# A change to a kernel

A Trainium2 kernel in raw Bass. Each change is traced through the code before it is run; then its result is given, and at the end why.

## The inputs

From the reference program:

~~~python
kernel_name = 'mk_conv_attn_hybrid_d2_conv_nchw384_bd3b13'
~~~

The reference program's inputs, by name, type and shape:

~~~text
x: float32 [8, 384, 32, 32]
L0_conv_norm_w: float32 [384]
L0_conv_in_proj_w: float32 [768, 384]
L0_conv_conv1d_w: float32 [384, 4]
L0_conv_conv1d_b: float32 [384]
L0_conv_x_proj_w: float32 [56, 384]
L0_conv_dt_proj_w: float32 [384, 24]
L0_conv_dt_proj_b: float32 [384]
L0_conv_A_log: float32 [384, 16]
L0_conv_D_param: float32 [384]
L0_conv_out_proj_w: float32 [384, 384]
L0_conv_scale_mod: float32 [1]
L0_conv_dw_w: float32 [384, 3, 3]
L0_conv_dw_b: float32 [384]
L0_conv_res_scale: float32 [1]
L1_attn_Wq: float32 [384, 384]
L1_attn_bq: float32 [384]
L1_attn_Wk: float32 [384, 384]
L1_attn_bk: float32 [384]
L1_attn_Wv: float32 [384, 384]
L1_attn_bv: float32 [384]
L1_attn_Wo: float32 [384, 384]
L1_attn_bo: float32 [384]
L1_ffn_c_fc_1: float32 [1536, 32]
L1_ffn_c_fc_2: float32 [1, 12]
L1_ffn_c_proj_1: float32 [32, 1536]
L1_ffn_c_proj_2: float32 [12, 1]
~~~

## The kernel

This version passes the check below. Parts that the changes do not touch are left out, as marked.

~~~python
from contextlib import ExitStack
import concourse.bass as bass
from concourse import mybir
F32 = mybir.dt.float32
BF16 = mybir.dt.bfloat16
ALU = mybir.AluOpType
ACT = mybir.ActivationFunctionType
AX = mybir.AxisListType.X
NB, C, HH, WW = 8, 384, 32, 32
L = HH * WW
KT = C // 128
HALF = L // 2
NS = 16
NTAP = 4
RANK = 24
NH, DH = 6, 64
QT = L // 128
FF = 1536
NF = FF // 128
KI = 32
WP = WW + 2
UP = L + 2 * (NTAP - 1)
ROWS = 2 * NS * KT
DROWS = NS * KT
VK = KT - 1
NG2 = 2 * NS
NHB = 5
YIN = 16 * 2 * NS
LAG = 2
(V_NW, V_CB, V_DTB, V_D, V_DWB, V_BQ, V_BK, V_BV, V_BO) = range(9)
V_CW, V_DW, V_A = 9, 13, 22
NV = V_A + NS
GROUPS = []
# ... lines 34 to 38 left out
FIRST = [min(n for n, grp in enumerate(GROUPS) if any(h == g[0] for g in grp)) for h in range(NH)]
LAST = [max(n for n, grp in enumerate(GROUPS) if any(h == g[0] for g in grp)) for h in range(NH)]
NG = len(GROUPS)
NPJ = 20
FGRP = 3
NFG = NF // FGRP
ITEMS = (
# ... lines 46 to 49 left out
    + [x for p in range(NG + 1) for x in (("scores", p, 0.9), ("values", p, 0.9))]
    + [("ctx_t", g, 0.4) for g in range(6)]
    + [("wo", t, 0.75) for t in range(6)]
    + [("ln_mean", 1, 0.8), ("ln_var", 1, 0.9), ("ln_scale", 1, 0.9), ("mlp_in", 0, 1.395)]
    + [x for c in range(2) for x in [("mlp", c * (NFG + 1) + q, 1.6 if q < NFG else 1.6) for q in range(NFG + 1)]
       + [("mlp_out", c, 0.7)]]
    + [("next_square", 0, 0.8), ("next_mean", 0, 1.0), ("next_norm", 0, 1.0)]
)
def slots():
    total = sum(w for _, _, w in ITEMS)
    out, at = [[] for _ in range(ROWS)], 0.0
    for kind, n, w in ITEMS:
        out[min(ROWS - 1, int(at * ROWS / total))].append((kind, n))
        at += w
    return out
SLOTS = slots()
NEXT = ("next_square", "next_mean", "next_norm")
CROWDED = [n for n in range(1, NG + 1) if any({("values", n - 1), ("scores", n)} <= set(row) for row in SLOTS)]
STEP = ("step_bc", "step_in", "step_log", "step_sum")
ALONE = [(kind, n) for kind, n, _ in ITEMS if kind not in NEXT + STEP]
def beside(r, layer1, more):
    return [(kind, n) for kind, n in SLOTS[r] if kind in STEP or layer1 and (more or kind not in NEXT)]
def hybrid_block(nc, x, chan, scal, k128, k32, w_in, w_x, w_dt, w_out, wq, wk, wv, wo, fc1, fc2, pr1, pr2, kept, bc_rows, out):
    with ExitStack() as ctx:
        def sb(name, shape, dt=F32):
            return ctx.enter_context(nc.sbuf_tensor(name, shape, dt))
        def sem(name):
            return ctx.enter_context(nc.semaphore(name))
        vec = sb("vec", [128, KT, NV])
# ... lines 79 to 87 left out
        k_w, o_w = w_ko, w_ko
        fc_bf = sb("fc_bf", [128, FF], BF16)
        mixed = sb("mixed", [128, C])
        dt_w = [mixed[32:32 + RANK, 0:C], mixed[96:96 + RANK, 0:C]]
        kout_w = mixed[64:64 + KI, 0:C]
        pr_w = sb("pr_w", [128, NF, KI])
        kin_w = sb("kin_w", [128, KT, 4 * KI])
# ... lines 95 to 97 left out
        delta = [sb("delta", [128, KT, L]), xres]
# ... lines 99 to 102 left out
        hb = [sb(f"hb{i}", [128, L]) for i in range(NHB)]
        b_row = [sb(f"b_row{i}", [128, L]) for i in range(2)]
        c_row = [sb(f"c_row{i}", [128, L]) for i in range(2)]
        narrow = sb("narrow", [128, L])
        dtr = [narrow[32:32 + RANK, :], narrow[96:96 + RANK, :]]
        rr = narrow[64:64 + KI, :]
        fc_raw, fc_part = (t[:, 0:2, :].rearrange("p k t -> p (k t)")[:, 0:FF] for t in (zs, y))
        early = du_f[:, 0, 0:256]
# ... lines 111 to 114 left out
        area2 = sb("area2", [128, KT * L])
# ... lines 116 to 118 left out
        def tiled(area):
            return area[:, 0:KT * L].rearrange("p (k t) -> p k t", k=KT)
# ... lines 121 to 126 left out
        soft = [[hb[0], hb[1], hb[2]], [tiled(area1)[:, k, :] for k in range(KT)]]
        uc = [uc_f, uc_b]
        du = [du_f, uc_b]
# ... lines 130 to 137 left out
        pBC = [ctx.enter_context(nc.psum_tensor(f"pBC{i}", [128, L], F32)) for i in range(2)]
        pW = ctx.enter_context(nc.psum_tensor("pW", [128, 4, HALF], F32))
# ... lines 140 to 142 left out
        dt_bank = [pBC[0], pBC[1], pS, pT, pS, pT]
        consts_in, prep_act, prep_dve, prep_pe, prep_pool, fc_split = (
            sem(n) for n in ("consts_in", "prep_act", "prep_dve", "prep_pe", "prep_pool", "fc_split"))
        x_in, xn_in, win_in, out_dma, kept_out, kept_in = (
            sem(n) for n in ("x_in", "xn_in", "win_in", "out_dma", "kept_out", "kept_in"))
# ... lines 148 to 150 left out
        dw_step, dwt_ready, dwp_step, sig_ready, loc_ready, xres_ready, cv_step, uc_ready = (
            sem(n) for n in ("dw_step", "dwt_ready", "dwp_step", "sig_ready", "loc_ready", "xres_ready",
                             "cv_step", "uc_ready"))
        xd_ready, xd_evac, yd_ready = (sem(n) for n in ("xd_ready", "xd_evac", "yd_ready"))
        dt_ready, relu_done, sp_abs, sp_exp, sp_ready, delta_ready, du_ready = (
            sem(n) for n in ("dt_ready", "relu_done", "sp_abs", "sp_exp", "sp_ready", "delta_ready", "du_ready"))
        da_ready, m1_done, scan_done, m2_done = (
            sem(n) for n in ("da_ready", "m1_done", "scan_done", "m2_done"))
        y_in = [sem(f"y_in{k}") for k in range(KT)]
# ... lines 160 to 164 left out
        yz_ready, op_ready, xa_ready = (sem(n) for n in ("yz_ready", "op_ready", "xa_ready"))
        ln_mean, ln_xc, ln_sq, ln_var, ln_log, ln_rs, ln_xn = (
            sem(n) for n in ("ln_mean", "ln_xc", "ln_sq", "ln_var", "ln_log", "ln_rs", "ln_xn"))
# ... lines 168 to 174 left out
        LOG_EXP = "natural_log_exp_and_others"
        def at(per, b, n):
            v = b * per + n
            return max(v, 0) if isinstance(v, int) else v
        def alone(b):
            return isinstance(b, int) and b == NB
        def scores_bank(b, n):
            return pBC[0] if alone(b) and n % 2 else pS
        def prob_bank(b, half):
            return pBC[1][:, half * HALF:(half + 1) * HALF] if alone(b) else pW[:, 2 + half, :]
        def out_bank(t):
            return pBC[t // 2][:, t % 2 * HALF:(t % 2 + 1) * HALF] if t < 4 else pW[:, t - 4, :]
        def latest(b):
            return min(b, NB - 1) if isinstance(b, int) else b
        def samples(eng, iteration):
            iteration(0, True, False, True)
            with eng.Fori(1, NB - 1) as b:
                iteration(b, True, True, True)
            iteration(NB - 1, True, True, False)
            iteration(NB, False, True, False)
        def rows():
            return [(r, r // DROWS, r % DROWS // KT, r % KT) for r in range(ROWS)]
        def flow(d, ap):
            return ap if d == 0 else ap[:, ::-1]
        block = ctx.enter_context(nc.Block())
        @block.sync
        def _(sp):
            def load_next(b):
                sp.dma_start(xnext, x[b].rearrange("(k p) t -> p k t", p=128)).then_inc(xn_in, 16)
# ... lines 204 to 217 left out
            def load_weight(dst, src, landed):
                sp.dma_start(dst[:, :, :], src.rearrange("(k p) e -> p k e", p=128)).then_inc(landed, 16)
# ... lines 220 to 222 left out
            def store_rows(b, d):
                sp.wait_ge(xd_evac, at(4, b, 2 * d + 2))
                sp.dma_start(bc_rows[d], bc_raw[d]).then_inc(bc_out[d], 16)
# ... lines 226 to 258 left out
            def iteration(b, layer0, layer1, more):
                if layer0:
                    sp.wait_ge(xa_ready, at(6, b, 0))
                    sp.dma_start(xres[:, :, :], x[b].rearrange("(k p) t -> p k t", p=128)).then_inc(x_in, 16)
                    store_rows(b, 0)
                    load_rows(b, 0)
                    load_rows(b, 1)
                    sp.wait_ge(xres_ready, at(3, b, 3))
                    sp.dma_start(kept.rearrange("(k p) t -> p k t", p=128), xres[:, :, :]).then_inc(kept_out, 16)
                    if more and not layer1:
                        sp.wait_ge(du_ready, at(6, b, 3))
                        load_next(b + 1)
                    store_rows(b, 1)
                    for g in range(2, NG2 + 2):
                        if g < NG2:
                            load_rows(b, g)
                        for r in range(KT * (g - 2), KT * (g - 1)):
                            for kind, n in beside(r, layer1, more):
                                beside_rows(kind, n, b, more)
                    sp.wait_ge(da_ready, at(ROWS, b, ROWS))
                    sp.wait_ge(kept_out, at(16, b, 16))
                    sp.dma_start(xres[:, :, :], kept.rearrange("(k p) t -> p k t", p=128)).then_inc(kept_in, 16)
                    sp.wait_ge(op_ready, at(6, b, 6))
                    load_weight(q_w, wq, q_in)
                else:
                    for kind, n in ALONE:
                        beside_rows(kind, n, b, more)
# ... lines 286 to 298 left out
        NCONST = 16 * 15
        @block.tensor
        def _(pe):
# ... lines 302 to 310 left out
            def project(bank, w, cols, src, toks, done):
                for k in range(KT):
                    mm = pe.matmul(bank, w[:, k, cols], src[:, k, toks], start=(k == 0), stop=(k == KT - 1))
                mm.then_inc(done, 1)
            def in_project(b, part):
# ... lines 316 to 319 left out
                for t in range(6 * part, 6 * part + 6):
                    m, c = t // 2, t % 2
                    if t % 6 >= 4:
                        pe.wait_ge(ip_evac, at(12, b, t - 3))
                    elif t >= 8:
                        pe.wait_ge(relu_done, at(6, b, 3))
                        pe.wait_ge(sp_abs, at(6, b, 3))
                    elif t >= 6:
                        pe.wait_ge(xd_evac, at(4, b, 2))
                    for k in range(KT):
                        mm = pe.matmul(pW[:, t % 4, :], ip_w[:, k, 128 * m:128 * m + 128],
# ... lines 331 to 333 left out
            def average(bank, src, toks, done):
                for k in range(KT):
                    mm = pe.matmul(bank, ones_c, src[:, k, toks], start=(k == 0), stop=(k == KT - 1))
                mm.then_inc(done, 1)
            def step_size(b, d, k):
                g = KT * d + k
                pe.wait_ge(xd_evac, at(4, b, (1, 1, 2, 4, 4, 4)[g]))
                if g < 3:
                    pe.wait_ge(xa_ready, at(6, b, 0))
                if g >= 4:
                    pe.wait_ge(relu_done, at(6, b, g - 1))
                    pe.wait_ge(sp_abs, at(6, b, g - 1))
                for c in range(2):
                    mm = pe.matmul(dt_bank[g][:, c * HALF:(c + 1) * HALF], dt_w[d][:, 128 * k:128 * k + 128],
                                   dtr[d][:, c * HALF:(c + 1) * HALF], start=True, stop=True)
                mm.then_inc(dt_ready, 1)
# ... lines 350 to 381 left out
            def item(kind, n, b):
# ... lines 383 to 385 left out
                elif kind == "ln_mean":
                    for c in range(2):
                        if n == 0:
                            pe.wait_ge(xa_ready, at(6, a, 6))
                            pe.wait_ge(relu_done, at(6, latest(b), 6))
                            pe.wait_ge(sp_abs, at(6, latest(b), 6))
                        else:
                            pe.wait_ge(wo_add, at(6, a, 6))
# ... lines 394 to 507 left out
            def iteration(b, layer0, layer1, more):
                if layer0:
                    if isinstance(b, int) and b == 0:
                        item("next_mean", 0, -1)
                        in_project(0, 0)
                    for d in range(2):
                        pe.wait_ge(ip_evac, at(12, b, 6 + 6 * d))
                        pe.wait_ge(uc_ready, at(6, b, 3 * d + 3))
                        for c in range(2):
                            for k in range(KT):
                                mm = pe.matmul(pW[0:56, 2 - 2 * d + c, :], xp_w[:, k, :],
                                               uc[d][:, k, c * HALF:(c + 1) * HALF], start=(k == 0), stop=(k == KT - 1))
                        mm.then_inc(xd_ready, 1)
                        if d == 0:
                            for k in range(KT):
                                step_size(b, 0, k)
                            in_project(b, 1)
                    for r, d, n, k in rows():
                        for kind, i in beside(r, layer1, more):
                            item(kind, i, b)
                    if more:
                        if not layer1:
                            item("next_mean", 0, b)
                        in_project(b + 1, 0)
                    for t in range(6):
                        m, c = t // 2, t % 2
                        if t == 0:
                            pe.wait_ge(yz_ready, at(3, b, 3))
                            pe.wait_ge(op_in, at(16, b, 16))
                            pe.wait_ge(x2_ready, at(2, b, 0))
                            if more:
                                pe.wait_ge(ip_evac, at(12, b + 1, 6))
                            pe.wait_ge(m2_done, at(ROWS, b, ROWS))
                        project(out_bank(t), op_w, slice(128 * m, 128 * m + 128), y,
                                slice(c * HALF, (c + 1) * HALF), op_ready)
                else:
                    for kind, i in ALONE:
                        item(kind, i, b)
            samples(pe, iteration)
        @block.scalar
        def _(act):
            act.wait_ge(consts_in, NCONST)
            act.wait_ge(prep_pool, 3)
            act.activation(vec[:, :, V_A:V_A + NS], vec[:, :, V_A:V_A + NS], ACT.Exp).then_inc(prep_act, 1)
            act.copy(ident_bf[:, :], ident)
            act.copy(causal_bf[:, :], early[:, 0:128]).then_inc(prep_act, 1)
            act.wait_ge(prep_dve, 1)
            def narrow_copies(b, d):
                act.wait_ge(xd_ready, at(2, b, d + 1))
                act.copy(dtr[d], pW[32:56, 2 - 2 * d:4 - 2 * d, :].rearrange("p b t -> p (b t)")).then_inc(xd_evac, 1)
                act.copy(bc_raw[d], pW[0:32, 2 - 2 * d:4 - 2 * d, :].rearrange("p b t -> p (b t)")).then_inc(xd_evac, 1)
            def soft_abs(b, d, k):
                if d == 0:
                    act.wait_ge(delta_ready, at(6, b, 0))
                else:
                    act.wait_ge(cv_step, at(24, b, 24))
                act.wait_ge(dt_ready, at(6, b, 3 * d + k + 1))
                act.activation(soft[d][k][:, :], dt_bank[KT * d + k][:, :], ACT.Abs,
                               bias=vec[:, k, V_DTB:V_DTB + 1]).then_inc(sp_abs, 1)
            def soft_exp(b, d, k):
                act.wait_ge(sp_abs, at(6, b, 3 * d + k + 1))
                act.activation(soft[d][k][:, :], soft[d][k][:, :], ACT.Exp, scale=-1.0).then_inc(sp_exp, 1)
            def soft_log(b, d, k):
                act.wait_ge(sp_exp, at(6, b, 3 * d + k + 1))
                act.activation(soft[d][k][:, :], soft[d][k][:, :], ACT.Ln, bias=1.0).then_inc(sp_ready, 1)
            def decay(b, r):
                d, k = r // DROWS, r % KT
                n = r % DROWS // KT
                act.wait_ge(m2_done, at(ROWS, b, r - 1))
                if r % DROWS < KT:
                    act.wait_ge(delta_ready, at(6, b, 3 * d + k + 1))
                act.activation(pBC[r % 2][:, :], delta[d][:, k, :], ACT.Exp,
                               scale=vec[:, k, V_A + n:V_A + n + 1]).then_inc(da_ready, 1)
            def tap(b, j):
# ... lines 582 to 590 left out
                act.activation(dst.rearrange("p (h w) -> p h w", w=WW), win, ACT.Identity,
                               bias=vec[:, VK, V_DWB:V_DWB + 1] if j == 0 else 0.0,
                               scale=vec[:, VK, V_DW + j:V_DW + j + 1]).then_inc(dwt_ready, 1)
            def silu_u(b, d):
                for k in range(KT):
                    act.wait_ge(cv_step, at(24, b, 12 * d + 9 + k + 1))
                    act.activation(uc[d][:, k, :], uc[d][:, k, :], ACT.Silu,
                                   bias=vec[:, k, V_CB:V_CB + 1]).then_inc(uc_ready, 1)
            def copy_u(b):
                for t in range(6):
                    m, c = t // 2, t % 2
                    act.wait_ge(ip_ready, at(12, b, t + 1))
                    act.wait_ge(pad_zero, at(6, b, 6))
                    act.copy(up[:, m, NTAP - 1 + c * HALF:NTAP - 1 + (c + 1) * HALF], pW[:, t % 4, :])\
                        .then_inc(ip_evac, 1)
                    if t >= 3:
                        tap(b, t - 3)
            def scale_ctx(b, g):
                a, st = b - 1, 2 * (g % 2)
                act.wait_ge(rinv_ready, at(NG, a, g + 1))
                act.wait_ge(pv_done, at(NG, a, g + 1))
                for t, (h, i, c0) in enumerate(GROUPS[g]):
                    cx = act.activation(ctxk[:, i, DH * h:DH * h + DH], pW[:, 3, DH * t:DH * t + DH], ACT.Identity,
                                        scale=stat[:, 2, st + t:st + t + 1])
                cx.then_inc(ctx_ready, 1)
            def pad_query(b, h):
                a, p0 = b - 1, DH * (h % 2)
                act.wait_ge(pad_o if h % 2 else pad_e, at(1, a, 1))
                act.wait_ge(pj_evac, at(NPJ, a, NPJ))
                if h >= 2:
                    act.wait_ge(s_ready, at(NG, a, LAST[h - 2] + 1))
                act.copy(q_pad[h % 2][p0:p0 + DH, :], qT[p0:p0 + DH, h // 2, :]).then_inc(qp_ready, 1)
            def item(kind, n, b, early):
# ... lines 624 to 626 left out
                elif kind == "step_in" and not early:
                    soft_abs(b, 1, n)
                    soft_exp(b, 1, n)
                    act.wait_ge(kept_out, at(16, b, 16))
                    act.activation(delta[1][:, n, :], dt_bank[KT + n][:, :], ACT.Relu,
                                   bias=vec[:, n, V_DTB:V_DTB + 1]).then_inc(relu_done, 1)
                elif kind == "step_log" and not early:
                    for k in range(KT):
                        soft_log(b, 1, k)
                elif kind == "ln_var" and early:
                    for c in range(2):
                        if n == 0:
                            act.wait_ge(du_ready, at(6, latest(b), 3))
                        act.wait_ge(ln_xc, at(4, a, 2 * n + c + 1))
                        toks = slice(c * HALF, (c + 1) * HALF)
# ... lines 642 to 732 left out
            def iteration(b, layer0, layer1, more):
                if layer0:
                    if isinstance(b, int) and b == 0:
                        act.preload_act_table_set(LOG_EXP)
                        item("next_square", 0, -1, True)
                        item("next_mean", 0, -1, False)
                        copy_u(0)
                    tap(b, 3)
                    tap(b, 4)
                    silu_u(b, 0)
                    tap(b, 5)
                    tap(b, 6)
                    narrow_copies(b, 0)
                    tap(b, 7)
                    tap(b, 8)
                    act.preload_act_table_set(LOG_EXP)
                    for k in range(KT):
                        soft_abs(b, 0, k)
                    for k in range(KT):
                        soft_exp(b, 0, k)
                    for k in range(KT):
                        soft_log(b, 0, k)
                    for k in range(KT):
                        if k < VK:
                            act.wait_ge(dw_step, at(9 * VK, b, 8 * VK + k + 1))
                        else:
                            act.wait_ge(dwp_step, at(8, b, 8))
                        act.activation(gate[:, k, :], gate[:, k, :], ACT.Sigmoid).then_inc(sig_ready, 1)
                    for t in range(6, 12):
                        m, c = t // 2 - 3, t % 2
                        act.wait_ge(ip_ready, at(12, b, t + 1))
                        act.wait_ge(yz_ready, at(3, b, 0))
                        act.activation(zs[:, m, c * HALF:(c + 1) * HALF], pW[:, t % 4, :], ACT.Silu)\
                            .then_inc(ip_evac, 1)
                    silu_u(b, 1)
                    act.preload_act_table_set(LOG_EXP)
                    decay(b, 0)
                    for r, d, n, k in rows():
                        for kind, i in beside(r, layer1, more):
                            item(kind, i, b, True)
                        if r + 1 < ROWS:
                            decay(b, r + 1)
                        for kind, i in beside(r, layer1, more):
                            item(kind, i, b, False)
                    if more:
                        if not layer1:
                            item("next_square", 0, b, True)
                            item("next_mean", 0, b, False)
                        copy_u(b + 1)
                else:
                    for kind, i in ALONE:
                        item(kind, i, b, True)
                        item(kind, i, b, False)
            samples(act, iteration)
        @block.vector
        def _(dve):
# ... lines 789 to 812 left out
            dve.tensor_copy(rs_col, small[:, 9:10])
            dve.tensor_tensor(g_col, small[:, 8:9], small[:, 9:10], ALU.mult).then_inc(prep_dve, 1)
            dve.wait_ge(prep_dve, 2)
            def relu(b, k):
                dve.wait_ge(sp_abs, at(6, b, k + 1))
                dve.wait_ge(da_ready, at(ROWS, b, 0))
                dve.tensor_scalar(delta[0][:, k, :], dt_bank[k][:, :], vec[:, k, V_DTB:V_DTB + 1], 0.0,
                                  ALU.add, ALU.max).then_inc(relu_done, 1)
            def soft_sum(b, d, k):
                dve.wait_ge(relu_done, at(6, b, 3 * d + k + 1))
                dve.wait_ge(sp_ready, at(6, b, 3 * d + k + 1))
                dve.tensor_tensor(delta[d][:, k, :], delta[d][:, k, :], soft[d][k][:, :], ALU.add)\
                   .then_inc(delta_ready, 1)
            def times_u(b, d, k):
                dve.wait_ge(delta_ready, at(6, b, 3 * d + k + 1))
                if d == 0:
                    dve.wait_ge(m1_done, at(ROWS, b, 0))
                    dve.wait_ge(xres_ready, at(3, b, 3))
                else:
                    dve.wait_ge(yd_ready, at(6, b, 6))
                dve.tensor_tensor(du[d][:, k, :], delta[d][:, k, :], uc[d][:, k, :], ALU.mult).then_inc(du_ready, 1)
            def depthwise(b, lo, hi):
                for step in range(lo, hi):
                    j, k = step // VK, step % VK
                    win = xnp[:, k, j // 3:j // 3 + HH, j % 3:j % 3 + WW]
                    acc = gate[:, k, :].rearrange("p (h w) -> p h w", w=WW)
                    w = vec[:, k, V_DW + j:V_DW + j + 1]
                    if j == 0:
                        dve.wait_ge(xn_ready, at(3, b, k + 1))
                        dve.tensor_scalar(acc, win, w, vec[:, k, V_DWB:V_DWB + 1], ALU.mult, ALU.add)\
                           .then_inc(dw_step, 1)
                    else:
                        dve.wait_ge(dw_step, at(9 * VK, b, step - VK + 1))
                        dve.scalar_tensor_tensor(out=acc, in0=win, scalar=w, in1=acc, op0=ALU.mult,
                                                 op1=ALU.add).then_inc(dw_step, 1)
            def finish(b, t):
                m, c = t // 2, t % 2
                toks = slice(c * HALF, (c + 1) * HALF)
                dve.wait_ge(op_ready, at(6, b, t + 1))
                dve.wait_ge(kept_in, at(16, b, 16))
                dve.wait_ge(out_dma, at(16, b, 0))
                dve.scalar_tensor_tensor(out=xa[:, m, toks], in0=out_bank(t), scalar=g_col,
                                         in1=xres[:, m, toks], op0=ALU.mult, op1=ALU.add).then_inc(xa_ready, 1)
            def causal(b, lo, hi):
                for step in range(lo, hi):
                    d, j, k = step // 12, step % 12 // KT, step % KT
                    off = j if d == 0 else 2 * (NTAP - 1) - j
                    src, w = up[:, k, off:off + L], vec[:, k, V_CW + j:V_CW + j + 1]
                    if j == 0:
                        dve.wait_ge(ip_evac, at(12, b, 2 * k + 2))
                        dve.wait_ge(xn_ready, at(3, b, 3))
                        dve.wait_ge(m1_done, at(ROWS, b, 0))
                        dve.tensor_scalar(uc[d][:, k, :], src, w, None, ALU.mult).then_inc(cv_step, 1)
                    else:
                        dve.wait_ge(cv_step, at(24, b, step - 2))
                        dve.scalar_tensor_tensor(out=uc[d][:, k, :], in0=src, scalar=w, in1=uc[d][:, k, :],
                                                 op0=ALU.mult, op1=ALU.add).then_inc(cv_step, 1)
            def skip(b, d):
                for k in range(KT):
                    dve.wait_ge(uc_ready, at(6, b, 3 * d + k + 1))
                    dcol = vec[:, k, V_D:V_D + 1]
                    if d == 0:
                        dve.wait_ge(op_ready, at(6, b, 0))
                        dve.tensor_scalar(y[:, k, :], uc[0][:, k, :], dcol, None, ALU.mult).then_inc(yd_ready, 1)
                    else:
                        dve.wait_ge(yd_ready, at(6, b, k + 1))
                        dve.scalar_tensor_tensor(out=y[:, k, :], in0=uc[1][:, k, :], scalar=dcol,
                                                 in1=y[:, k, :], op0=ALU.mult, op1=ALU.add).then_inc(yd_ready, 1)
            def scan_row(b, r, n, k, d):
                dve.wait_ge(da_ready, at(ROWS, b, r + 1))
                dve.wait_ge(m1_done, at(ROWS, b, r + 1))
                buf = pBC[r % 2][:, :]
                dve.tensor_tensor_scan(flow(d, buf), flow(d, buf), flow(d, hb[r % NHB][:, :]), 0.0,
                                       ALU.mult, ALU.add).then_inc(scan_done, 1)
            def output_row(b, r, n, k, d):
                g = NS * d + n
                if k == 0:
                    dve.wait_ge(c_in[g % 2], at(16 * NS, b, 16 * (g // 2 + 1)))
                dve.wait_ge(scan_done, at(ROWS, b, r + 1))
                dve.tensor_tensor(hb[r % NHB][:, :], pBC[r % 2][:, :], c_row[g % 2][:, :], ALU.mult)\
                   .then_inc(m2_done, 1)
            def item(kind, n, b, early):
                a = b - 1
                if kind == "step_sum" and not early:
                    soft_sum(b, 1, n)
                    times_u(b, 1, n)
                elif kind == "ln_mean" and not early:
                    for c in range(2):
                        toks = slice(c * HALF, (c + 1) * HALF)
                        if n == 0:
                            dve.wait_ge(ip_ready, at(12, latest(b), 12))
                        dve.wait_ge(ln_mean, at(4, a, 2 * n + c + 1))
                        dve.tensor_tensor(lnx_of[n][:, :, toks], xa[:, :, toks],
                                          pW[:, 2 * c:2 * c + 1, :].broadcast_to([128, KT, HALF]),
# ... lines 907 to 931 left out
                elif kind == "wo" and not early:
                    m, c = n // 2, n % 2
                    toks = slice(c * HALF, (c + 1) * HALF)
                    dve.wait_ge(wo_ready, at(6, a, n + 1))
                    dve.scalar_tensor_tensor(out=xa[:, m, toks], in0=pW[:, n % 4, :], scalar=vec[:, m, V_BO:V_BO + 1],
                                             in1=xa[:, m, toks], op0=ALU.add, op1=ALU.add).then_inc(wo_add, 1)
                elif kind == "mlp_in" and not early:
                    dve.wait_ge(xr_step, at(5, a, 1))
                    dve.tensor_tensor(xr_rest[:, :], pS, xr_a, ALU.subtract).then_inc(xr_step, 1)
                    dve.wait_ge(xr_step, at(5, a, 2))
# ... lines 942 to 965 left out
            def iteration(b, layer0, layer1, more):
                if layer0:
                    if isinstance(b, int) and b == 0:
                        item("next_norm", 0, -1, True)
                    depthwise(b, 0, 8)
                    causal(b, 0, 12)
                    if not (isinstance(b, int) and b == 0):
                        for t in range(6):
                            finish(b - 1, t)
                    depthwise(b, 8, 18)
                    for k in range(KT):
                        relu(b, k)
                    causal(b, 12, 24)
                    for k in range(KT):
                        soft_sum(b, 0, k)
                    for k in range(KT):
                        dve.wait_ge(sig_ready, at(3, b, k + 1))
                        acc = gate[:, k, :].rearrange("p (h w) -> p h w", w=WW)
                        dve.scalar_tensor_tensor(out=acc, in0=acc, scalar=rs_col, in1=xnp[:, k, 1:1 + HH, 1:1 + WW],
                                                 op0=ALU.mult, op1=ALU.mult).then_inc(loc_ready, 1)
                    skip(b, 0)
                    skip(b, 1)
                    for k in range(KT):
                        times_u(b, 0, k)
                    for r, d, n, k in rows():
                        for kind, i in beside(r, layer1, more):
                            item(kind, i, b, True)
                        scan_row(b, r, n, k, d)
                        output_row(b, r, n, k, d)
                        for kind, i in beside(r, layer1, more):
                            item(kind, i, b, False)
                    if more and not layer1:
                        item("next_norm", 0, b, True)
                    if not more:
                        for t in range(6):
                            finish(b, t)
                else:
                    for kind, i in ALONE:
                        item(kind, i, b, True)
                        item(kind, i, b, False)
            samples(dve, iteration)
        @block.gpsimd
        def _(pool):
            pool.memset(small[0:1, 32:33], 1.0).then_inc(prep_pool, 1)
            pool.memset(narrow[:, :], 0.0).then_inc(prep_pool, 1)
            pool.memset(stat[:, :, :], 0.0).then_inc(prep_pool, 1)
            def item(kind, n, b):
                a = b - 1
                if (kind, n) == ("proj", 14):
                    pool.wait_ge(pj_ready, at(NPJ, a, 12))
                    pool.memset(q_pad[0], 0.0).then_inc(pad_e, 1)
                elif (kind, n) == ("scores", 0):
                    pool.wait_ge(pj_ready, at(NPJ, a, NPJ))
                    pool.memset(q_pad[1], 0.0).then_inc(pad_o, 1)
            def input_row(b, r, n, k, d):
                g = NS * d + n
                if k == 0:
                    pool.wait_ge(b_in[g % 2], at(16 * NS, b, 16 * (g // 2 + 1)))
                if n == 0:
                    pool.wait_ge(du_ready, at(6, b, 3 * d + k + 1))
                if r >= NHB:
                    pool.wait_ge(y_in[(r - NHB) % KT], at(YIN, b, 16 * ((r - NHB) // KT + 1)))
                pool.tensor_tensor(hb[r % NHB][:, :], du[d][:, k, :], b_row[g % 2][:, :], ALU.mult)\
                    .then_inc(m1_done, 1)
            def sum_row(b, r):
                k = r % KT
                pool.wait_ge(m2_done, at(ROWS, b, r + 1))
                if r < KT:
                    pool.wait_ge(yd_ready, at(6, b, 6))
                else:
                    pool.wait_ge(y_in[k], at(YIN, b, 16 * (r // KT)))
                pool.dma_start(y[:, k, :], hb[r % NHB][:, :], accum_op=ALU.add).then_inc(y_in[k], 16)
            def iteration(b, layer0, layer1, more):
                if layer0:
                    for j in range(1, 9):
                        pool.wait_ge(dwt_ready, at(9, b, j + 1))
                        pool.wait_ge(dwp_step, at(8, b, j - 1))
                        pool.tensor_tensor(gate[:, VK, :], gate[:, VK, :], hb[3 + j % 2][:, :], ALU.add)\
                            .then_inc(dwp_step, 1)
                    for k in range(KT):
                        pool.wait_ge(loc_ready, at(3, b, k + 1))
                        pool.wait_ge(x_in, at(16, b, 16))
                        pool.tensor_tensor(xres[:, k, :], xres[:, k, :], gate[:, k, :], ALU.add).then_inc(xres_ready, 1)
                    for r, d, n, k in rows():
                        for kind, i in beside(r, layer1, more):
                            item(kind, i, b)
                        input_row(b, r, n, k, d)
                        if r >= LAG:
                            sum_row(b, r - LAG)
                    for r in range(ROWS - LAG, ROWS):
                        sum_row(b, r)
                    for k in range(KT):
                        pool.wait_ge(y_in[k], at(YIN, b, YIN))
                        pool.wait_ge(ip_evac, at(12, b, 12))
                        pool.tensor_tensor(y[:, k, :], y[:, k, :], zs[:, k, :], ALU.mult).then_inc(yz_ready, 1)
                else:
                    for kind, i in ALONE:
                        item(kind, i, b)
            for b in range(NB + 1):
                iteration(b, b < NB, b > 0, b < NB - 1)
def constants():
# ... lines 1067 to 1071 left out
    c[0:96, 384:416] = np.tile(np.eye(32), (3, 1))
# ... lines 1073 to 1079 left out
def kernel(**inputs):
# ... lines 1081 to 1083 left out
    i0 = {n[8:]: np.asarray(v) for n, v in inputs.items() if n.startswith("L0_conv_")}
    at = {n[8:]: np.asarray(v) for n, v in inputs.items() if n.startswith("L1_attn_")}
# ... lines 1086 to 1088 left out
    arrays = {
# ... lines 1090 to 1096 left out
        "k32": k32,
        "w_in": i0["in_proj_w"].T,
        "w_x": np.concatenate([xp[RANK:], xp[:RANK]], 0).T,
        "w_dt": i0["dt_proj_w"].T,
        "w_out": i0["out_proj_w"].T,
        "wq": at["Wq"], "wk": at["Wk"], "wv": at["Wv"], "wo": at["Wo"],
        "fc1": ff["c_fc_1"].T, "fc2": ff["c_fc_2"].T, "pr1": ff["c_proj_1"].T, "pr2": ff["c_proj_2"],
# ... lines 1104 to 1106 left out
    for name, a in arrays.items():
        a = np.ascontiguousarray(a)
        feed[f"in_{name}"] = a
        args.append(nc.dram_tensor(f"in_{name}", a.shape, mybir.dt.from_np(a.dtype), kind="ExternalInput").ap())
    out = nc.dram_tensor("out_x", (NB, C, L), F32, kind="ExternalOutput").ap()
    kept = nc.dram_tensor("kept_residual", (C, L), F32, kind="Internal").ap()
    bc_rows = nc.dram_tensor("bc_rows", (2, 2 * NS, L), F32, kind="Internal").ap()
# ... lines 1114 to 1117 left out
~~~

## The check

Each version is built for the chip and then run in the instruction-level simulator with its race detector on. The run must end, and the outputs must be finite and agree with the reference within bounds. A version can fail by a data race, a semaphore race, a deadlock, NaN or inf, wrong values, a read of memory that it has not written, or a refusal by the build. The simulator fills memory that was never written with NaN and refuses most reads of bytes that still belong to an earlier tile. The race detector takes semaphore waits and drains, with what follows from them, as order. Queue order serves between TensorE's matmuls and transposes, except in the row-tile case below; on another engine it does not order a compute instruction's write after an earlier compute instruction's read, whatever the distance. It also counts as data races, when nothing orders them, two engines on one PSUM bank and 32-partition quadrant, reads included; two matmuls from different row tiles of one tiling mode into one bank and quadrant; and two Pool instructions in which different Q7 cores both read or both write the same 16 partitions, the cores being counted from each operand's start partition. A wait on an engine's compute instruction covers its earlier compute instructions. Most reads of SBUF or PSUM bytes last written under another tensor's name are refused, padding included.

## Change 1, to the kernel above

~~~diff
--- before.py
+++ after.py
@@ -25,7 +25,7 @@
 VK = KT - 1
 NG2 = 2 * NS
 NHB = 5
-YIN = 16 * 2 * NS
+YIN = 16 * (2 * NS + 1)
 LAG = 2
 (V_NW, V_CB, V_DTB, V_D, V_DWB, V_BQ, V_BK, V_BV, V_BO) = range(9)
 V_CW, V_DW, V_A = 9, 13, 22
@@ -50,7 +50,7 @@
     + [x for p in range(NG + 1) for x in (("scores", p, 0.9), ("values", p, 0.9))]
     + [("ctx_t", g, 0.4) for g in range(6)]
     + [("wo", t, 0.75) for t in range(6)]
-    + [("ln_mean", 1, 0.8), ("ln_var", 1, 0.9), ("ln_scale", 1, 0.9), ("mlp_in", 0, 1.395)]
+    + [("ln_mean", 1, 0.8), ("ln_var", 1, 0.9), ("ln_scale", 1, 0.9), ("mlp_in", 0, 1.6), ("mlp_split", 0, 1.0)]
     + [x for c in range(2) for x in [("mlp", c * (NFG + 1) + q, 1.6 if q < NFG else 1.6) for q in range(NFG + 1)]
        + [("mlp_out", c, 0.7)]]
     + [("next_square", 0, 0.8), ("next_mean", 0, 1.0), ("next_norm", 0, 1.0)]
@@ -63,9 +63,11 @@
         at += w
     return out
 SLOTS = slots()
+for _k in range(KT):
+    SLOTS[6 + 3 * _k].append(("step_du", _k))
 NEXT = ("next_square", "next_mean", "next_norm")
 CROWDED = [n for n in range(1, NG + 1) if any({("values", n - 1), ("scores", n)} <= set(row) for row in SLOTS)]
-STEP = ("step_bc", "step_in", "step_log", "step_sum")
+STEP = ("step_bc", "step_in", "step_log", "step_sum", "step_du")
 ALONE = [(kind, n) for kind, n, _ in ITEMS if kind not in NEXT + STEP]
 def beside(r, layer1, more):
     return [(kind, n) for kind, n in SLOTS[r] if kind in STEP or layer1 and (more or kind not in NEXT)]
@@ -88,7 +90,7 @@
         k_w, o_w = w_ko, w_ko
         fc_bf = sb("fc_bf", [128, FF], BF16)
         mixed = sb("mixed", [128, C])
-        dt_w = [mixed[32:32 + RANK, 0:C], mixed[96:96 + RANK, 0:C]]
+        dt_w = [mixed[32:33 + RANK, 0:C], mixed[96:97 + RANK, 0:C]]
         kout_w = mixed[64:64 + KI, 0:C]
         pr_w = sb("pr_w", [128, NF, KI])
         kin_w = sb("kin_w", [128, KT, 4 * KI])
@@ -104,7 +106,7 @@
         b_row = [sb(f"b_row{i}", [128, L]) for i in range(2)]
         c_row = [sb(f"c_row{i}", [128, L]) for i in range(2)]
         narrow = sb("narrow", [128, L])
-        dtr = [narrow[32:32 + RANK, :], narrow[96:96 + RANK, :]]
+        dtr = [narrow[32:33 + RANK, :], narrow[96:97 + RANK, :]]
         rr = narrow[64:64 + KI, :]
         fc_raw, fc_part = (t[:, 0:2, :].rearrange("p k t -> p (k t)")[:, 0:FF] for t in (zs, y))
         early = du_f[:, 0, 0:256]
@@ -194,6 +196,8 @@
             iteration(NB, False, True, False)
         def rows():
             return [(r, r // DROWS, r % DROWS // KT, r % KT) for r in range(ROWS)]
+        def slot(r):
+            return (r + KT) % NHB
         def flow(d, ap):
             return ap if d == 0 else ap[:, ::-1]
         block = ctx.enter_context(nc.Block())
@@ -322,8 +326,7 @@
                     if t % 6 >= 4:
                         pe.wait_ge(ip_evac, at(12, b, t - 3))
                     elif t >= 8:
-                        pe.wait_ge(relu_done, at(6, b, 3))
-                        pe.wait_ge(sp_abs, at(6, b, 3))
+                        pe.wait_ge(delta_ready, at(6, b, 3))
                     elif t >= 6:
                         pe.wait_ge(xd_evac, at(4, b, 2))
                     for k in range(KT):
@@ -341,8 +344,11 @@
                 if g < 3:
                     pe.wait_ge(xa_ready, at(6, b, 0))
                 if g >= 4:
-                    pe.wait_ge(relu_done, at(6, b, g - 1))
-                    pe.wait_ge(sp_abs, at(6, b, g - 1))
+                    if g == 4:
+                        pe.wait_ge(delta_ready, at(6, b, 3))
+                    else:
+                        pe.wait_ge(relu_done, at(3, b, 1))
+                        pe.wait_ge(sp_abs, at(6, b, 4))
                 for c in range(2):
                     mm = pe.matmul(dt_bank[g][:, c * HALF:(c + 1) * HALF], dt_w[d][:, 128 * k:128 * k + 128],
                                    dtr[d][:, c * HALF:(c + 1) * HALF], start=True, stop=True)
@@ -387,7 +393,7 @@
                     for c in range(2):
                         if n == 0:
                             pe.wait_ge(xa_ready, at(6, a, 6))
-                            pe.wait_ge(relu_done, at(6, latest(b), 6))
+                            pe.wait_ge(relu_done, at(3, latest(b), 3))
                             pe.wait_ge(sp_abs, at(6, latest(b), 6))
                         else:
                             pe.wait_ge(wo_add, at(6, a, 6))
@@ -554,7 +560,7 @@
             act.wait_ge(prep_dve, 1)
             def narrow_copies(b, d):
                 act.wait_ge(xd_ready, at(2, b, d + 1))
-                act.copy(dtr[d], pW[32:56, 2 - 2 * d:4 - 2 * d, :].rearrange("p b t -> p (b t)")).then_inc(xd_evac, 1)
+                act.copy(dtr[d][0:RANK, :], pW[32:56, 2 - 2 * d:4 - 2 * d, :].rearrange("p b t -> p (b t)")).then_inc(xd_evac, 1)
                 act.copy(bc_raw[d], pW[0:32, 2 - 2 * d:4 - 2 * d, :].rearrange("p b t -> p (b t)")).then_inc(xd_evac, 1)
             def soft_abs(b, d, k):
                 if d == 0:
@@ -562,8 +568,7 @@
                 else:
                     act.wait_ge(cv_step, at(24, b, 24))
                 act.wait_ge(dt_ready, at(6, b, 3 * d + k + 1))
-                act.activation(soft[d][k][:, :], dt_bank[KT * d + k][:, :], ACT.Abs,
-                               bias=vec[:, k, V_DTB:V_DTB + 1]).then_inc(sp_abs, 1)
+                act.activation(soft[d][k][:, :], dt_bank[KT * d + k][:, :], ACT.Abs).then_inc(sp_abs, 1)
             def soft_exp(b, d, k):
                 act.wait_ge(sp_abs, at(6, b, 3 * d + k + 1))
                 act.activation(soft[d][k][:, :], soft[d][k][:, :], ACT.Exp, scale=-1.0).then_inc(sp_exp, 1)
@@ -596,6 +601,12 @@
                     act.wait_ge(cv_step, at(24, b, 12 * d + 9 + k + 1))
                     act.activation(uc[d][:, k, :], uc[d][:, k, :], ACT.Silu,
                                    bias=vec[:, k, V_CB:V_CB + 1]).then_inc(uc_ready, 1)
+            def skip(b, d):
+                for k in range(KT):
+                    act.wait_ge(uc_ready, at(6, b, 3 * d + k + 1))
+                    act.wait_ge(op_ready if d == 0 else delta_ready, at(6, b, 0 if d == 0 else k + 1))
+                    act.activation(y[:, k, :] if d == 0 else hb[k][:, :], uc[d][:, k, :], ACT.Identity,
+                                   scale=vec[:, k, V_D:V_D + 1]).then_inc(yd_ready, 1)
             def copy_u(b):
                 for t in range(6):
                     m, c = t // 2, t % 2
@@ -628,8 +639,7 @@
                     soft_abs(b, 1, n)
                     soft_exp(b, 1, n)
                     act.wait_ge(kept_out, at(16, b, 16))
-                    act.activation(delta[1][:, n, :], dt_bank[KT + n][:, :], ACT.Relu,
-                                   bias=vec[:, n, V_DTB:V_DTB + 1]).then_inc(relu_done, 1)
+                    act.activation(delta[1][:, n, :], dt_bank[KT + n][:, :], ACT.Relu).then_inc(relu_done, 1)
                 elif kind == "step_log" and not early:
                     for k in range(KT):
                         soft_log(b, 1, k)
@@ -766,7 +776,9 @@
                             .then_inc(ip_evac, 1)
                     silu_u(b, 1)
                     act.preload_act_table_set(LOG_EXP)
+                    skip(b, 0)
                     decay(b, 0)
+                    skip(b, 1)
                     for r, d, n, k in rows():
                         for kind, i in beside(r, layer1, more):
                             item(kind, i, b, True)
@@ -813,24 +825,21 @@
             dve.tensor_copy(rs_col, small[:, 9:10])
             dve.tensor_tensor(g_col, small[:, 8:9], small[:, 9:10], ALU.mult).then_inc(prep_dve, 1)
             dve.wait_ge(prep_dve, 2)
-            def relu(b, k):
-                dve.wait_ge(sp_abs, at(6, b, k + 1))
-                dve.wait_ge(da_ready, at(ROWS, b, 0))
-                dve.tensor_scalar(delta[0][:, k, :], dt_bank[k][:, :], vec[:, k, V_DTB:V_DTB + 1], 0.0,
-                                  ALU.add, ALU.max).then_inc(relu_done, 1)
             def soft_sum(b, d, k):
-                dve.wait_ge(relu_done, at(6, b, 3 * d + k + 1))
                 dve.wait_ge(sp_ready, at(6, b, 3 * d + k + 1))
-                dve.tensor_tensor(delta[d][:, k, :], delta[d][:, k, :], soft[d][k][:, :], ALU.add)\
-                   .then_inc(delta_ready, 1)
-            def times_u(b, d, k):
-                dve.wait_ge(delta_ready, at(6, b, 3 * d + k + 1))
                 if d == 0:
-                    dve.wait_ge(m1_done, at(ROWS, b, 0))
-                    dve.wait_ge(xres_ready, at(3, b, 3))
+                    dve.wait_ge(da_ready, at(ROWS, b, 0))
+                    dve.scalar_tensor_tensor(out=delta[0][:, k, :], in0=dt_bank[k][:, :], scalar=0.0,
+                                             in1=soft[0][k][:, :], op0=ALU.max, op1=ALU.add).then_inc(delta_ready, 1)
                 else:
-                    dve.wait_ge(yd_ready, at(6, b, 6))
-                dve.tensor_tensor(du[d][:, k, :], delta[d][:, k, :], uc[d][:, k, :], ALU.mult).then_inc(du_ready, 1)
+                    dve.wait_ge(relu_done, at(3, b, k + 1))
+                    dve.tensor_tensor(delta[1][:, k, :], delta[1][:, k, :], soft[1][k][:, :], ALU.add)\
+                       .then_inc(delta_ready, 1)
+            def times_u(b, k):
+                dve.wait_ge(delta_ready, at(6, b, k + 1))
+                dve.wait_ge(m1_done, at(ROWS, b, 0))
+                dve.wait_ge(xres_ready, at(3, b, 3))
+                dve.tensor_tensor(du[0][:, k, :], delta[0][:, k, :], uc[0][:, k, :], ALU.mult).then_inc(du_ready, 1)
             def depthwise(b, lo, hi):
                 for step in range(lo, hi):
                     j, k = step // VK, step % VK
@@ -867,35 +876,23 @@
                         dve.wait_ge(cv_step, at(24, b, step - 2))
                         dve.scalar_tensor_tensor(out=uc[d][:, k, :], in0=src, scalar=w, in1=uc[d][:, k, :],
                                                  op0=ALU.mult, op1=ALU.add).then_inc(cv_step, 1)
-            def skip(b, d):
-                for k in range(KT):
-                    dve.wait_ge(uc_ready, at(6, b, 3 * d + k + 1))
-                    dcol = vec[:, k, V_D:V_D + 1]
-                    if d == 0:
-                        dve.wait_ge(op_ready, at(6, b, 0))
-                        dve.tensor_scalar(y[:, k, :], uc[0][:, k, :], dcol, None, ALU.mult).then_inc(yd_ready, 1)
-                    else:
-                        dve.wait_ge(yd_ready, at(6, b, k + 1))
-                        dve.scalar_tensor_tensor(out=y[:, k, :], in0=uc[1][:, k, :], scalar=dcol,
-                                                 in1=y[:, k, :], op0=ALU.mult, op1=ALU.add).then_inc(yd_ready, 1)
             def scan_row(b, r, n, k, d):
                 dve.wait_ge(da_ready, at(ROWS, b, r + 1))
                 dve.wait_ge(m1_done, at(ROWS, b, r + 1))
                 buf = pBC[r % 2][:, :]
-                dve.tensor_tensor_scan(flow(d, buf), flow(d, buf), flow(d, hb[r % NHB][:, :]), 0.0,
+                dve.tensor_tensor_scan(flow(d, buf), flow(d, buf), flow(d, hb[slot(r)][:, :]), 0.0,
                                        ALU.mult, ALU.add).then_inc(scan_done, 1)
             def output_row(b, r, n, k, d):
                 g = NS * d + n
                 if k == 0:
                     dve.wait_ge(c_in[g % 2], at(16 * NS, b, 16 * (g // 2 + 1)))
                 dve.wait_ge(scan_done, at(ROWS, b, r + 1))
-                dve.tensor_tensor(hb[r % NHB][:, :], pBC[r % 2][:, :], c_row[g % 2][:, :], ALU.mult)\
+                dve.tensor_tensor(hb[slot(r)][:, :], pBC[r % 2][:, :], c_row[g % 2][:, :], ALU.mult)\
                    .then_inc(m2_done, 1)
             def item(kind, n, b, early):
                 a = b - 1
                 if kind == "step_sum" and not early:
                     soft_sum(b, 1, n)
-                    times_u(b, 1, n)
                 elif kind == "ln_mean" and not early:
                     for c in range(2):
                         toks = slice(c * HALF, (c + 1) * HALF)
@@ -935,7 +932,7 @@
                     dve.wait_ge(wo_ready, at(6, a, n + 1))
                     dve.scalar_tensor_tensor(out=xa[:, m, toks], in0=pW[:, n % 4, :], scalar=vec[:, m, V_BO:V_BO + 1],
                                              in1=xa[:, m, toks], op0=ALU.add, op1=ALU.add).then_inc(wo_add, 1)
-                elif kind == "mlp_in" and not early:
+                elif kind == "mlp_split" and not early:
                     dve.wait_ge(xr_step, at(5, a, 1))
                     dve.tensor_tensor(xr_rest[:, :], pS, xr_a, ALU.subtract).then_inc(xr_step, 1)
                     dve.wait_ge(xr_step, at(5, a, 2))
@@ -973,8 +970,6 @@
                         for t in range(6):
                             finish(b - 1, t)
                     depthwise(b, 8, 18)
-                    for k in range(KT):
-                        relu(b, k)
                     causal(b, 12, 24)
                     for k in range(KT):
                         soft_sum(b, 0, k)
@@ -983,10 +978,8 @@
                         acc = gate[:, k, :].rearrange("p (h w) -> p h w", w=WW)
                         dve.scalar_tensor_tensor(out=acc, in0=acc, scalar=rs_col, in1=xnp[:, k, 1:1 + HH, 1:1 + WW],
                                                  op0=ALU.mult, op1=ALU.mult).then_inc(loc_ready, 1)
-                    skip(b, 0)
-                    skip(b, 1)
-                    for k in range(KT):
-                        times_u(b, 0, k)
+                    for k in range(KT):
+                        times_u(b, k)
                     for r, d, n, k in rows():
                         for kind, i in beside(r, layer1, more):
                             item(kind, i, b, True)
@@ -1007,7 +1000,7 @@
         @block.gpsimd
         def _(pool):
             pool.memset(small[0:1, 32:33], 1.0).then_inc(prep_pool, 1)
-            pool.memset(narrow[:, :], 0.0).then_inc(prep_pool, 1)
+            pool.memset(narrow[:, :], 1.0).then_inc(prep_pool, 1)
             pool.memset(stat[:, :, :], 0.0).then_inc(prep_pool, 1)
             def item(kind, n, b):
                 a = b - 1
@@ -1017,24 +1010,28 @@
                 elif (kind, n) == ("scores", 0):
                     pool.wait_ge(pj_ready, at(NPJ, a, NPJ))
                     pool.memset(q_pad[1], 0.0).then_inc(pad_o, 1)
+                elif kind == "step_du":
+                    pool.wait_ge(delta_ready, at(6, b, 4 + n))
+                    pool.wait_ge(yd_ready, at(6, b, 6))
+                    pool.tensor_tensor(du[1][:, n, :], delta[1][:, n, :], uc[1][:, n, :], ALU.mult).then_inc(du_ready, 1)
             def input_row(b, r, n, k, d):
                 g = NS * d + n
                 if k == 0:
                     pool.wait_ge(b_in[g % 2], at(16 * NS, b, 16 * (g // 2 + 1)))
                 if n == 0:
                     pool.wait_ge(du_ready, at(6, b, 3 * d + k + 1))
-                if r >= NHB:
-                    pool.wait_ge(y_in[(r - NHB) % KT], at(YIN, b, 16 * ((r - NHB) // KT + 1)))
-                pool.tensor_tensor(hb[r % NHB][:, :], du[d][:, k, :], b_row[g % 2][:, :], ALU.mult)\
+                if r >= NHB - KT:
+                    pool.wait_ge(y_in[(r + KT - NHB) % KT], at(YIN, b, 16 * ((r + KT - NHB) // KT + 1)))
+                pool.tensor_tensor(hb[slot(r)][:, :], du[d][:, k, :], b_row[g % 2][:, :], ALU.mult)\
                     .then_inc(m1_done, 1)
             def sum_row(b, r):
                 k = r % KT
                 pool.wait_ge(m2_done, at(ROWS, b, r + 1))
-                if r < KT:
-                    pool.wait_ge(yd_ready, at(6, b, 6))
-                else:
-                    pool.wait_ge(y_in[k], at(YIN, b, 16 * (r // KT)))
-                pool.dma_start(y[:, k, :], hb[r % NHB][:, :], accum_op=ALU.add).then_inc(y_in[k], 16)
+                pool.wait_ge(y_in[k], at(YIN, b, 16 * (r // KT + 1)))
+                pool.dma_start(y[:, k, :], hb[slot(r)][:, :], accum_op=ALU.add).then_inc(y_in[k], 16)
+            def sum_skip(b, k):
+                pool.wait_ge(yd_ready, at(6, b, 4 + k))
+                pool.dma_start(y[:, k, :], hb[k][:, :], accum_op=ALU.add).then_inc(y_in[k], 16)
             def iteration(b, layer0, layer1, more):
                 if layer0:
                     for j in range(1, 9):
@@ -1049,6 +1046,9 @@
                     for r, d, n, k in rows():
                         for kind, i in beside(r, layer1, more):
                             item(kind, i, b)
+                        if r == NHB - KT:
+                            for skip_k in range(KT):
+                                sum_skip(b, skip_k)
                         input_row(b, r, n, k, d)
                         if r >= LAG:
                             sum_row(b, r - LAG)
@@ -1097,7 +1097,7 @@
         "k32": k32,
         "w_in": i0["in_proj_w"].T,
         "w_x": np.concatenate([xp[RANK:], xp[:RANK]], 0).T,
-        "w_dt": i0["dt_proj_w"].T,
+        "w_dt": np.concatenate([i0["dt_proj_w"].T, i0["dt_proj_b"][None]], 0),
         "w_out": i0["out_proj_w"].T,
         "wq": at["Wq"], "wk": at["Wk"], "wv": at["Wv"], "wo": at["Wo"],
         "fc1": ff["c_fc_1"].T, "fc2": ff["c_fc_2"].T, "pr1": ff["c_proj_1"].T, "pr2": ff["c_proj_2"],
~~~

### Trace

1. Hunks in order.
- `YIN` becomes 16*33 = 528. `mlp_in` weighs 1.6 and `mlp_split` is added. `step_du` k is appended to `SLOTS[6]`, `[9]`, `[12]` and joins `STEP`.
- `dt_w` and `dtr` grow to 25 partitions (32..56, 96..120). `slot(r)` is (r+3)%5.
- `in_project` for t>=8 and `step_size` for g=4 wait on `delta_ready`. g=5 waits on `relu_done` 3b+1 and `sp_abs` 6b+4. `ln_mean` uses 3 per sample.
- The narrow copy writes 24 rows. Abs and Relu lose the bias.
- `skip` moves to ACT: d=0 writes `y`, d=1 writes `hb[0..2]`. DVE `relu` goes. `soft_sum` d=0 reads PSUM directly. `times_u` keeps d=0 only, and Pool does d=1.
- The DVE residual split moves to `mlp_split`. The `narrow` memset is 1.0. Pool gains `sum_skip`. `w_dt` gains the bias row.

2. Bias row. `w_dt` is 25 x 384 and lands in `mixed[32:57]` and `mixed[96:121]`; `kout_w` is 64..95, so there is no overlap. Row 24 of `dtr` is partition 56 or 120. Pool's `memset(narrow[:, :], 1.0)` writes it, and the copy `dtr[d][0:RANK, :]` leaves it alone. `rr` covers 64..95 only. PE reads it after `xd_evac`, an ACT increment that follows `prep_pool` 3. The matmul therefore gives dt + bias, and Abs and Relu need none. K=25 from 32 or 96 stays in one row strip.

3. `soft_sum` d=0: max(dt,0) plus soft, with one PSUM input and one SBUF input, which is legal. Could a bank be overwritten before this later read? `decay(b,0)` writes pBC[0] after `delta_ready` 6b+1, `decay(b,1)` writes pBC[1] after 6b+2, and g=4 writes pS after 6b+3. PE `ln_mean` 0 waits for `relu_done` 3b+3 from the same sample's `step_in`; g=4 precedes that. For g=5 on pT, the g=3 readers are Abs (`sp_abs` 6b+4) and Relu (`relu_done` 3b+1). Both are waited for.

4. `delta[0]` overwrite: `da_ready` ROWS*b covers the decays. The earlier DVE `times_u` reads reach DVE again through `du_ready`, Pool `m1_done` and `scan_row`'s wait. Closed.

5. Does `in_project` t=8 waiting for `delta_ready` 3 make a cycle? `soft_sum` needs `sp_ready` (ACT, before its t=6 evacuations) and causal 12..23, whose `ip_evac` waits are at most 6. ACT's sigmoids need depthwise, earlier on DVE, and Pool's `dwp_step`, which needs taps already done. No cycle appears.

6. ACT `skip`. d=0 waits for `uc_ready` and `op_ready` 6b, so the previous output projection has read `y`, and through `yz_ready` the DMAs on `y` have ended. d=1 writes `hb[k]`, the same buffer as `soft[0][k]`; its last reader is `soft_sum(b,0,k)`, and the wait `delta_ready` 6b+k+1 closes that. Identity with a per-partition scale matches the engine's func(scale*in+bias).

7. Slots by hand. Row 0 gives 3, row 1 gives 4, row 2 gives 0, row 3 gives 1, row 4 gives 2, row 5 gives 3. Rows 0 and 1 meet no skip buffer. At row 2, `sum_skip` 0..2 is issued first, then the wait `y_in[0]` 16 frees hb[0]. Row 3 waits `y_in[1]` 16, row 4 waits `y_in[2]` 16. Row 5 waits `y_in[0]` 32, which is row 0's DMA, issued at r=2. Row 50 has virtual index 48: `y_in[0]` 16*17, the DMA of row 45, which used slot 3 as row 50 does. Row 95: 93 gives `y_in[0]` 512, row 90's. All agree.

8. Accumulates on `y`. `sum_skip` k waits `yd_ready` 4+k, hence ACT's d=0 writes too. `sum_row` r waits 16*(r//3+1): row 0 waits 16, row 3 waits 32, row 95 waits 512 and ends at 528 = YIN. The Trainium skill (DMA page) says an accumulating DMA must wait for the earlier one's semaphore; each does, and only one is in flight per `y_in[k]`.

9. Was the tap buffer safe? Row 0 now writes hb[3]. Pool's reads of hb[3], hb[4] for `dwp_step` precede `sig_ready`, `loc_ready`, `xres_ready`, `du_ready`, and `input_row` 0 waits on the last. At the sample end rows 95 and 91 use hb[3] and hb[4] instead of 93 and 94. The guard in `tap` for the next sample is left out; a guard through `yz_ready` would cover all three chains. Nothing shown decides it.

10. `step_du`. It writes uc_b in place after `delta_ready` 4+n and `yd_ready` 6, so ACT's skip reads are over; PE's reads of uc[1] precede `xd_ready`, which the step sizes follow. `du_ready` 1..3 come from DVE and 4..6 from Pool. Pool has waited for the first three in rows 0..2, and DVE's next-sample increments follow `m1_done` ROWS. No mixed count. `xres` is reloaded after `da_ready` ROWS, which through `m2_done`, scan and `m1_done` follows these Pool reads.

11. Can Pool at row 6 block for ever? It needs DVE `step_sum` 0 in a row at most 5, since scan 6 needs `m1_done` 7. Likewise `step_sum` 1 by row 8 and 2 by row 11. Those items lie in the omitted ITEMS lines, so their rows cannot be formed. The new weight adds 1.205 and only pulls them earlier. Open, with nothing shown against it.

12. `uc_f` now has a late ACT reader. Pool `sum_skip` waits `yd_ready` 6, so DVE's next causal after `m1_done` covers it. Layer-1 LayerNorm work passes PE's wait on `relu_done` 3b+3, an ACT increment after both skips. Closed even if a LayerNorm buffer shares that area.

13. `mlp_split`: the printed DVE body still waits `xr_step` 1 and keeps its order, with no item between it and `mlp_in`. ACT decays one row ahead, so a one-row lag can be served. The consumers are left out. `ALONE` includes the new kind.

14. Removed blocks: `relu_done` now has ACT only, three per sample, and the printed waits use 3. `yd_ready` stays six per sample.

15. Nothing printed fails. The riskiest new access is Pool's row 2 write to hb[0], which the skip DMA reads; `pool.wait_ge(y_in[(r + KT - NHB) % KT], ...)` closes it. The residual risk is the unseen placement of `step_sum` and the unseen guard in `tap`. The forecast is a pass.

Verdict before the run: it passes the check (chance of passing: 75 in 100).

### Result

The version failed with a data race.

~~~text
RaceCondition: Single-core race (core 0)
READ(area2) without proper synchronization with prior op WRITE(area2) that updates xn_in to 32, but this READ only waited on xn_in >= 16. The prior op is SDMA packets on HWDGE queue of SP (qSPDynamicHW) engines 0,1,2,3,4,5,6,7,8,9,10,11,12,13,14,15 (#27 on engine 0).
Prior Instruction I-88 :  SP DMACopy wait:S[du_ready]>=3 out=[dt.float32@area2_set:[[3072, 128], [1024, 3], [1, 1024]]] in=[dt.float32@in_x_set+393216:[[1024, 128], [131072, 3], [1, 1024]]] queue=qSPDynamicHW mode=Copy oob_is_err=True cce_op=AluOpType.bypass single_packet=False ant_dge_precooked=True  update:S[xn_in]+=16
Current Instruction I-5317 : ACT Activation wait:S[op_ready]>=0 out=[dt.float32@y_set:[[3072, 128], [1, 1024]]] in=[dt.float32@area2_set:[[3072, 128], [1, 1024]], 0, dt.float32@vec_set+3:[[114, 128], [1, 1]], 0] func=ActivationFunctionType.Identity  update:S[yd_ready]++1
~~~

## Trying a fix

The prior write is `load_next(1)` on SP, which fills `area2` after `du_ready` >= 3 and raises `xn_in` to 32. The current read is ACT's `skip(0, 0)`: it has `op_ready` >= 0, writes `y` and raises `yd_ready`, so its input `uc[0]` lies in `area2`, as the load's target does. Before the change DVE ran `skip` ahead of `times_u`, so the third `du_ready` covered both reads of `uc[0]`. The change moved `skip` to ACT, and `times_u` now covers only its own read. A repair can put ACT's three reads before `du_ready` 6b+3. A wait in SP's branch would cover that load alone; one in `times_u` also serves the printed ACT wait in `ln_var` and likely left-out waits on that count.

~~~diff
--- before.py
+++ after.py
@@ -837,4 +837,5 @@
                        .then_inc(delta_ready, 1)
             def times_u(b, k):
+                dve.wait_ge(yd_ready, at(6, b, k + 1))
                 dve.wait_ge(delta_ready, at(6, b, k + 1))
                 dve.wait_ge(m1_done, at(ROWS, b, 0))
~~~

The third `du_ready` now follows `yd_ready` 6b+3, hence all three reads of `uc[0]` by ACT, and the load waits for it. No cycle appears: `skip(b, 0)` waits for `uc_ready` and the earlier `op_ready`, and neither these nor ACT's work ahead of it (the sigmoids, the `zs` Silus, `silu_u(b, 1)`) needs this sample's `times_u`. All `yd_ready` increments come from ACT, so counts stay exact. The left-out `tap` guard and the rows of `step_sum` may still hide a second fault. Chance of passing: 81 in 100.

The patched version deadlocked.

~~~text
DeadlockException: Deadlock detected!
simulate(): machine quiescent with 7 timeline(s) still parked — deadlock:
  Core 0: ACT waits for an instruction of its own.
  The program has branches, so an instruction said to be still to come may never run.
  Core 0: ACT is stuck at I-6015 (TensorCopy, kernel.py:633): pj_evac (Sem170) is 19 and must be >= 20. ACT I-5866 (Activation, kernel.py:673) adds 1 on each pass of its loop, and ACT is stuck in that loop at I-6015; 59 more instructions would add to it.
  Core 0: PE is stuck at I-1763 (RegisterAlu, just before kernel.py:372): pj_evac (Sem170) is 19 and must be >= 20. ACT I-5866 (Activation, kernel.py:673) adds 1 on each pass of its loop, and ACT is stuck in that loop at I-6015; 59 more instructions would add to it.
[cut]
~~~

### A second try, on top of the first

The run shows that the race is gone and that a deadlock it hid now shows. ACT's `pad_query` copy, line 633, waits for `pj_evac` 20 at 19, as PE does; the heading says that ACT waits for an instruction of its own. Likely the last `proj` evacuation now shares a row with `scores` 0: each row runs every early item before any late one. Change 1 raised `mlp_in` from 1.395 to 1.6 and added 1.0, so `total` grew by 1.205 and `at * ROWS / total` put earlier items in lower rows. A repair has to restore `total`. Weights 0.0 and 1.395 give every old item its former row and `mlp_split` that of `mlp_in`. `step_sum` may slip back one row, so `step_du` moves one row too.

~~~diff
--- before.py
+++ after.py
@@ -51,5 +51,5 @@
     + [("ctx_t", g, 0.4) for g in range(6)]
     + [("wo", t, 0.75) for t in range(6)]
-    + [("ln_mean", 1, 0.8), ("ln_var", 1, 0.9), ("ln_scale", 1, 0.9), ("mlp_in", 0, 1.6), ("mlp_split", 0, 1.0)]
+    + [("ln_mean", 1, 0.8), ("ln_var", 1, 0.9), ("ln_scale", 1, 0.9), ("mlp_in", 0, 0.0), ("mlp_split", 0, 1.395)]
     + [x for c in range(2) for x in [("mlp", c * (NFG + 1) + q, 1.6 if q < NFG else 1.6) for q in range(NFG + 1)]
        + [("mlp_out", c, 0.7)]]
@@ -65,5 +65,5 @@
 SLOTS = slots()
 for _k in range(KT):
-    SLOTS[6 + 3 * _k].append(("step_du", _k))
+    SLOTS[7 + 3 * _k].append(("step_du", _k))
 NEXT = ("next_square", "next_mean", "next_norm")
 CROWDED = [n for n in range(1, NG + 1) if any({("values", n - 1), ("scores", n)} <= set(row) for row in SLOTS)]
~~~

The sum is again the passing kernel's, so the `proj` and `scores` items regain rows that ran to the end. Sample 0 already passed `step_du` at rows 6, 9 and 12; rows 7, 10 and 13 absorb a slip of one row in `step_sum`, and row 48 is the first to need the products. The left-out `tap` guard and layer-1 code that has not yet run with the new waits remain the risk. Chance of passing: 80 in 100.

The patched version passed the check.

The run confirms both patches together; the patched version was not run on a chip. The `yd_ready` wait cures the race, with more order than the load needs: DVE's d=0 products now wait for ACT's skips. A wait on sync before `load_next` would be narrower. The 0.0 weight gives up a separate place for `mlp_split`. "A repair has to restore `total`" is too strong: separate rows suffice. That sharing, and the slip of `step_sum` for which `step_du` was moved, were guesses at left-out lines. No run tried the restored total without that move, so whether the move is needed is not shown.

## Why change 1 failed

Before the change, `skip(b, 0)` stood ahead of `times_u` on DVE, so `du_ready` 3 came after every early read of `uc_f`. On ACT the skip follows the sigmoids, the `zs` Silus and `silu_u(b, 1)`, while DVE can reach `du_ready` 3 once the sigmoids and the local sums are done. The message reports a read and a DMA's write of the same bytes with no order between them. One must be ordered after the other. Here the load has to come after the read, and its wait for `du_ready` 3 no longer ensures that.

The second rule comes from the row loops. On an in-order engine, a wait in a row's early pass cannot be met by an increment in its own late pass. The left-out ACT lines likely held such a pair for `pj_evac` 20. The former `total` would have kept it apart. The run with that total restored ended, which fits this but does not show the pair.

A chip would be harmed by the race (not run): the Trainium skill's overview page says engines run independently except for semaphores, so the skip can multiply x[1] instead of u.

The trace in hindsight. Step 12 went wrong. It noticed that "`uc_f` now has a late ACT reader" but tested only DVE's next causal convolution and the layer-1 LayerNorm, then closed. Sync's `load_next` was never visited, although its line `sp.wait_ge(du_ready, at(6, b, 3))` is printed. The overlap itself is not printed. Yet a load into `xnext` that waits for the products with `uc[0]` points to a buffer read up to there.

Step 14 counted `relu_done` and `yd_ready` increments but did not ask which waits on later DVE increments had covered the removed skips. Step 10 counted `du_ready` without following its waiter on sync.

Step 11 saw that the new weight adds 1.205 and pulls items earlier, but weighed that for `step_sum` alone. Every item before the tail moves with `total`, so pairs that must not share a row, `proj` and `scores` likely among them, had to be asked about too; the left-out lines keep their rows from being computed. Step 15's "Nothing printed fails" falls with step 12. The slot and `y_in` counts in steps 7 and 8 recount correctly.

To carry over. When a read moves from one engine to another, find every wait on any later increment of the old engine, DMA loads on sync included, and check whether it was also standing for the moved read. When a weight changes a shared total, treat the row of every item as possibly changed, and check again each pair that must not share a row.
